# Attention phase: moving the low-half subtraction of selected score tiles wholly onto GpSimd, with VectorE only signalling for them

A Trainium2 kernel in raw Bass, reviewed for correctness before it was run.

## The reference

~~~python
import numpy as np
import jax
import jax.numpy as jnp
def _softmax(x, axis=-1):
    return jax.nn.softmax(x, axis=axis)
def _gelu(x):
    return jax.nn.gelu(x, approximate=True)
def _silu(x):
    return jax.nn.silu(x)
def _sigmoid(x):
    return jax.nn.sigmoid(x)
def _layernorm(x, axis=-1, eps=1e-05):
    m = jnp.mean(x, axis=axis, keepdims=True)
    v = jnp.var(x, axis=axis, keepdims=True)
    return (x - m) / jnp.sqrt(v + eps)
def _scatter_add(tgt, idx, src, axis=0):
    return tgt.at[idx].add(src)
def _segment_sum(src, seg, n):
    return jax.ops.segment_sum(src, seg, n)
kernel_name = 'mk_adj_ffn_d1_adj_r2_ef4ee1'
def setup_inputs(seed: int=0):
    np.random.seed(seed)
    _w = jnp.asarray
    def _rec_inputs():
        import jax
        import jax.numpy as jnp
        _gk = jax.random.key(seed)
        x = -0.0005207 + 1.001 * jax.random.normal(jax.random.fold_in(_gk, 1), (3327, 128), jnp.float32)
        _a = jax.random.bernoulli(jax.random.fold_in(_gk, 2), 0.00120228, (3327, 3327))
        adj = _a.astype(jnp.int32)
        return (x, adj)
    x, adj = _rec_inputs()
    def _L0_gnn_setup():
        import jax, jax.numpy as jnp
        import numpy as np
        N, D, H = (4096, 128, 128)
        KEEP_RATIO = 0.5
        TEMP = 1.0
        COS_EPS = 0.0001
        NEG = -9000000000000000.0
        def _cos_normalize(x):
            n = jnp.linalg.norm(x, axis=-1, keepdims=True)
            return x / jnp.maximum(n, COS_EPS)
        key = jax.random.key(seed)
        k1, k2, k3, k4 = jax.random.split(key, 4)
        features = jax.random.normal(k1, (N, D), dtype=jnp.float32)
        adj = jax.random.randint(k2, (N, N), 0, 2, dtype=jnp.int32)
        Wq = jax.random.normal(k3, (H, D), dtype=jnp.float32) * 0.001
        Wk = jax.random.normal(k4, (H, D), dtype=jnp.float32) * 0.001
        return {'features': features, 'adj': adj, 'Wq': Wq, 'Wk': Wk}
    _L0_gnn_all = _L0_gnn_setup()
    _L0_gnn_in = {k: v for k, v in _L0_gnn_all.items() if k in ('Wq', 'Wk')}
    del _L0_gnn_all
    def _L0_ffn_setup():
        import jax, jax.numpy as jnp
        import numpy as np
        B, T, C = (64, 192, 128)
        NH, NKV = (4, 2)
        HD = C // NH
        NREP = NH // NKV
        NE, TOPK = (8, 2)
        HID = int(8 / 3 * C)
        EPS_RMS = 1e-06
        def _rope_tables(t_len):
            inv_freq = 1.0 / 10000.0 ** (np.arange(0, HD, 2, dtype=np.float32) / HD)
            t = np.arange(t_len, dtype=np.float32)
            freqs = np.outer(t, inv_freq)
            emb = np.concatenate([freqs, freqs], axis=-1)
            return (jnp.asarray(np.cos(emb)), jnp.asarray(np.sin(emb)))
        def _rotate_half(x):
            h = x.shape[-1] // 2
            return jnp.concatenate([-x[..., h:], x[..., :h]], axis=-1)
        def _rmsnorm(v, w):
            return v * jax.lax.rsqrt(jnp.mean(v * v, axis=-1, keepdims=True) + EPS_RMS) * w
        key = jax.random.key(seed)
        ks = jax.random.split(key, 10)
        s = lambda k, shape: jax.random.normal(k, shape, jnp.float32) * 0.02
        return {'x': jax.random.normal(ks[0], (B, T, C), jnp.float32), 'ln1_w': jnp.ones((C,), jnp.float32), 'ln2_w': jnp.ones((C,), jnp.float32), 'wq': s(ks[1], (NH * HD, C)), 'wk': s(ks[2], (NKV * HD, C)), 'wv': s(ks[3], (NKV * HD, C)), 'wo': s(ks[4], (C, C)), 'router_w': s(ks[5], (NE, C)), 'w1': s(ks[6], (NE, HID, C)), 'w2': s(ks[7], (NE, C, HID)), 'w3': s(ks[8], (NE, HID, C))}
    _L0_ffn_all = _L0_ffn_setup()
    _L0_ffn_in = {k: v for k, v in _L0_ffn_all.items() if k in ('ln1_w', 'ln2_w', 'wq', 'wk', 'wv', 'wo', 'router_w', 'w1', 'w2', 'w3')}
    del _L0_ffn_all
    return {'x': x, 'adj': adj, 'L0_gnn_Wq': _L0_gnn_in['Wq'], 'L0_gnn_Wk': _L0_gnn_in['Wk'], 'L0_ffn_ln1_w': _L0_ffn_in['ln1_w'], 'L0_ffn_ln2_w': _L0_ffn_in['ln2_w'], 'L0_ffn_wq': _L0_ffn_in['wq'], 'L0_ffn_wk': _L0_ffn_in['wk'], 'L0_ffn_wv': _L0_ffn_in['wv'], 'L0_ffn_wo': _L0_ffn_in['wo'], 'L0_ffn_router_w': _L0_ffn_in['router_w'], 'L0_ffn_w1': _L0_ffn_in['w1'], 'L0_ffn_w2': _L0_ffn_in['w2'], 'L0_ffn_w3': _L0_ffn_in['w3']}
def reference(x, adj, L0_gnn_Wq, L0_gnn_Wk, L0_ffn_ln1_w, L0_ffn_ln2_w, L0_ffn_wq, L0_ffn_wk, L0_ffn_wv, L0_ffn_wo, L0_ffn_router_w, L0_ffn_w1, L0_ffn_w2, L0_ffn_w3):
    import jax
    import jax.numpy as jnp
    def _L0_gnn_ref(features, adj, Wq, Wk):
        import jax, jax.numpy as jnp
        import numpy as np
        N, D, H = (4096, 128, 128)
        KEEP_RATIO = 0.5
        TEMP = 1.0
        COS_EPS = 0.0001
        NEG = -9000000000000000.0
        def _cos_normalize(x):
            n = jnp.linalg.norm(x, axis=-1, keepdims=True)
            return x / jnp.maximum(n, COS_EPS)
        Qn = _cos_normalize(features @ Wq.T)
        Kn = _cos_normalize(features @ Wk.T)
        raw_att = Kn @ Qn.T
        att = jnp.where(adj > 0, raw_att, NEG) * TEMP
        att = jax.nn.softmax(att, axis=1)
        prop_fea = att @ features
        adj_mask = (jnp.sum(adj, axis=1) > 0).astype(features.dtype)[:, None]
        prop_fea = adj_mask * prop_fea + (1.0 - adj_mask) * features
        return (1.0 - KEEP_RATIO) * prop_fea + KEEP_RATIO * features
    def _L0_ffn_ref(x, ln1_w, ln2_w, wq, wk, wv, wo, router_w, w1, w2, w3):
        import jax, jax.numpy as jnp
        import numpy as np
        B, T, C = (64, 192, 128)
        NH, NKV = (4, 2)
        HD = C // NH
        NREP = NH // NKV
        NE, TOPK = (8, 2)
        HID = int(8 / 3 * C)
        EPS_RMS = 1e-06
        def _rope_tables(t_len):
            inv_freq = 1.0 / 10000.0 ** (np.arange(0, HD, 2, dtype=np.float32) / HD)
            t = np.arange(t_len, dtype=np.float32)
            freqs = np.outer(t, inv_freq)
            emb = np.concatenate([freqs, freqs], axis=-1)
            return (jnp.asarray(np.cos(emb)), jnp.asarray(np.sin(emb)))
        def _rotate_half(x):
            h = x.shape[-1] // 2
            return jnp.concatenate([-x[..., h:], x[..., :h]], axis=-1)
        def _rmsnorm(v, w):
            return v * jax.lax.rsqrt(jnp.mean(v * v, axis=-1, keepdims=True) + EPS_RMS) * w
        Bx, Tx, Cx = x.shape
        h = _rmsnorm(x, ln1_w)
        q = (h @ wq.T).reshape(Bx, Tx, NH, HD).transpose(0, 2, 1, 3)
        k = (h @ wk.T).reshape(Bx, Tx, NKV, HD).transpose(0, 2, 1, 3)
        v = (h @ wv.T).reshape(Bx, Tx, NKV, HD).transpose(0, 2, 1, 3)
        cos, sin = _rope_tables(Tx)
        cos, sin = (cos[None, None], sin[None, None])
        q = q * cos + _rotate_half(q) * sin
        k = k * cos + _rotate_half(k) * sin
        k = jnp.repeat(k, NREP, axis=1)
        v = jnp.repeat(v, NREP, axis=1)
        scores = jnp.einsum('bhtd,bhsd->bhts', q, k) / jnp.sqrt(jnp.float32(HD))
        causal = jnp.tril(jnp.ones((Tx, Tx), dtype=bool))
        scores = jnp.where(causal[None, None], scores, jnp.float32(-1e+30))
        att = jax.nn.softmax(scores, axis=-1)
        y = jnp.einsum('bhts,bhsd->bhtd', att, v).transpose(0, 2, 1, 3).reshape(Bx, Tx, Cx)
        x = x + y @ wo.T
        flat = _rmsnorm(x, ln2_w).reshape(-1, Cx)
        probs = jax.nn.softmax(flat @ router_w.T, axis=-1)
        tp, ti = jax.lax.top_k(probs, TOPK)
        tp = tp / (jnp.sum(tp, axis=-1, keepdims=True) + 1e-09)
        weights = jnp.sum(tp[..., None] * jax.nn.one_hot(ti, NE, dtype=flat.dtype), axis=1)
        out = jnp.zeros_like(flat)
        for e in range(NE):
            hh = jax.nn.silu(flat @ w1[e].T) * (flat @ w3[e].T)
            out = out + weights[:, e:e + 1] * (hh @ w2[e].T)
        return x + out.reshape(Bx, Tx, Cx)
    x = x + _L0_gnn_ref(_layernorm(x, axis=-1), adj, L0_gnn_Wq, L0_gnn_Wk)
    x = x + _L0_ffn_ref(_layernorm(x, axis=-1)[None], L0_ffn_ln1_w, L0_ffn_ln2_w, L0_ffn_wq, L0_ffn_wk, L0_ffn_wv, L0_ffn_wo, L0_ffn_router_w, L0_ffn_w1, L0_ffn_w2, L0_ffn_w3)[0]
    return x
_drawn_inputs = setup_inputs
def setup_inputs(seed=0):
    import zlib
    import numpy as np
    out = dict(_drawn_inputs(seed))
    spreads = {'L0_ffn_ln1_w': (1.0, 0.6), 'L0_ffn_ln2_w': (1.0, 0.6)}
    factors = {'L0_gnn_Wq': 4.779,
     'L0_gnn_Wk': 4.739,
     'L0_ffn_wq': 8.0,
     'L0_ffn_wk': 8.0,
     'L0_ffn_wv': 8.0,
     'L0_ffn_wo': 8.0,
     'L0_ffn_router_w': 8.0,
     'L0_ffn_w1': 8.0,
     'L0_ffn_w2': 8.0,
     'L0_ffn_w3': 8.0}
    for name, (base, spread) in spreads.items():
        noise = np.random.default_rng([zlib.crc32(name.encode()), seed]).standard_normal(out[name].shape)
        drawn = base * np.exp(spread * noise) if base else spread * noise
        out[name] = jnp.asarray(drawn.astype(out[name].dtype))
    for name, factor in factors.items():
        out[name] = (out[name] * factor).astype(out[name].dtype)
    return out
~~~

## The kernel before

This version passed the check below.

Parts that the change does not touch are left out, as marked.

~~~python
from contextlib import ExitStack
import numpy as np
import concourse.bass as bass
from concourse import mybir
F32 = mybir.dt.float32
F16 = mybir.dt.float16
I32 = mybir.dt.int32
ALU = mybir.AluOpType
ACT = mybir.ActivationFunctionType
X = mybir.AxisListType.X
P = 128
NTOK = 3327
C = 128
NT = -(-NTOK // P)
NB = NT // 2
BT = 2 * P
TP = NT * P
NH, NKV, HD = 4, 2, 32
PC = 704
VW = 2 * HD + 1
NE = 8
HID = int(8 / 3 * C)
HC = -(-HID // P)
HW = HC * P
LN_EPS = 1e-5
RMS_EPS = 1e-6
COS_EPS = 1e-4
UNIT = 64.0
SCALE = float(HD) ** -0.5
FAR = -60000.0
LOWEST = -3.0e38
class Count:
# ... lines 33 to 36 left out
    def up(self, by=1):
        self.eng.reg_add(self.reg, self.reg, by)
    def now(self):
        return self.reg
def wait(eng, sem, value):
# ... lines 42 to 58 left out
def graph_ffn_program(nc, x, adj, w_small, w1, w3, w2, rope, tables, tables16, out):
    ctx = ExitStack()
    with ctx:
        def sb(name, shape, dt):
            return ctx.enter_context(nc.sbuf_tensor(name, shape, dt))
        def sem(name):
            return ctx.enter_context(nc.semaphore(name))
        X1 = sb("X1", [P, NT, C], F32)
        H1 = sb("H1", [P, NT, C + 1], F32)
        U = sb("U", [P, NT, C], F32)
# ... lines 69 to 120 left out
        EH = [tmp[:, 512 * k:512 * k + 512].bitcast(F16) for k in range(2)]
        EL = [tmp[:, 1024 + 512 * k:1536 + 512 * k].bitcast(F16) for k in range(2)]
        h_bytes = H1[:, :, :].rearrange("p t c -> p (t c)")
        E = [h_bytes[:, 1024 * k:1024 * k + 1024] for k in range(2)]
# ... lines 125 to 132 left out
        OT = sb("OT", [P, NKV, 512], F32)
# ... lines 134 to 136 left out
        LG = sb("LG", [P, NT, NE], F32)
        R = [sb(f"R{k}", [P, NT, NE], F32) for k in range(4)]
        GW = sb("GW", [P, NT, NE], F32)
        rs = sb("rs", [P, 6, NT], F32)
        ps = ctx.enter_context(nc.psum_tensor("ps", [P, 8, 512], F32))
# ... lines 142 to 161 left out
        e_full, eh_used = sem("e_full"), sem("eh_used")
        s_ready, e_ready, el_pool, el_dve, pv_done, ot_ready = map(sem, (
            "s_ready", "e_ready", "el_pool", "el_dve", "pv_done", "ot_ready"))
        w_halved = sem("w_halved")
        fh_done, fl_done, lg_done, lg_kept = map(sem, ("fh_done", "fl_done", "lg_done", "lg_kept"))
# ... lines 167 to 169 left out
        STACKS = 3 * NH + 3 * NKV
        STACKED = [(0, 4), (4, NB)]
        STORED = [(0, 7), (7, 11), (11, NB)]
        block = ctx.enter_context(nc.Block())
        P2N, P4N = NB, 2 * NB
        UN = 2 * NB
        RING = 2
# ... lines 177 to 197 left out
                    sp.dma_start(adj2[:, slot, k * hj:(k + 1) * hj, :],
                                 adj[i, :, k * hj:(k + 1) * hj, :]).then_inc(adj_in[k], 16)
            load_adj(0, 0)
            for k in range(2):
                sp.wait_ge(adj_in[k], 16)
            load_adj(1, 1)
            for i in range(2, NB):
                sp.wait_ge(g_masked, RING + NT * (i - 1))
                for k in range(2):
                    sp.wait_ge(adj_in[k], 16 * i)
                load_adj(i, i % 2)
            sp.wait_ge(g_masked, RING + NT * (NB - 1))
            sp.dma_start(rope_f, rope).then_inc(rope_in, 16)
            for part, (b0, b1) in enumerate(STACKED):
                sp.wait_ge(ql_done, b1)
                sp.wait_ge(qh_done, b1)
                for h in range(NH):
                    for row, half in ((1, QKh), (2, QKh), (3, QKl)):
                        sp.dma_start(Qs[32 * row:32 * row + 32, b0:b1, h, :],
                                     half[HD * h:HD * h + HD, 0, b0 * BT:b1 * BT]
                                     .rearrange("p (b t) -> p b t", t=BT)).then_inc(stacks_in[part], 16)
                for g in range(NKV):
                    for row, half in ((1, QKh), (2, QKl), (3, QKh)):
                        sp.dma_start(Ks[32 * row:32 * row + 32, g, b0 * BT:b1 * BT],
                                     half[HD * g:HD * g + HD, 1, b0 * BT:b1 * BT]).then_inc(stacks_in[part], 16)
            for part in range(len(STACKED)):
                sp.wait_ge(stacks_in[part], 16 * STACKS)
            sp.dma_start(W1f, w1).then_inc(w_in, 16)
            sp.dma_start(W3f, w3).then_inc(w_in, 16)
            sp.wait_ge(w_halved, 2 * NE)
            sp.dma_start(W2f, w2).then_inc(w2_in, 16)
            for n, (b0, b1) in enumerate(STORED):
                sp.wait_ge(acc_done, (NE - 2) * NB + 2 * b1)
                sp.dma_start(out[:, 2 * b0:2 * b1, :], U[:, 2 * b0:2 * b1, :]).then_inc(stored, 16)
            sp.wait_ge(stored, 16 * len(STORED))
        @block.gpsimd
        def _(pool):
            pool.memset(H1[:, :, C:C + 1], 1.0).then_inc(filled, 1)
            pool.memset(zero16[:, :], 0.0).then_inc(filled, 1)
            pool.memset(bias[:, 0:1], LN_EPS).then_inc(filled, 1)
            pool.memset(bias[:, 1:2], RMS_EPS).then_inc(filled, 1)
            pool.memset(V16[:, :, :, HD:HD + 1], 1.0).then_inc(filled, 1)
            def keep_h(i):
                pool.wait_ge(norm_ready, i + 1)
                pool.tensor_tensor(H1[:, bass.ts(i, 2), 0:C], nb_[:, :, :],
                                   ones.unsqueeze(1).to_broadcast([P, 2, C]), ALU.mult).then_inc(h_kept, 1)
            pool.wait_ge(tab_in, 32)
            with pool.Fori(0, NB) as i:
                keep_h(i)
            pool.memset(Ks[0:32, :, :], 0.0).then_inc(pool_step, 1)
            pool.wait_ge(pool_step, 1)
            pool.memset(Ks[0:NH, :, :], 1.0).then_inc(filled, 1)
            pool.memset(Qs[0:32, :, :, :], 0.0).then_inc(filled, 1)
            def rope_add(i):
                pool.wait_ge(rope_parts, i + 1)
                wait(pool, qh_done, i)
                pool.tensor_tensor(qr, ra, rb, ALU.add).then_inc(rope_sum, 1)
            def q_low(i):
                pool.wait_ge(qh_done, i + 1)
                pool.tensor_tensor(QKl[:, :, bass.ts(i, BT)], qr.rearrange("p (a t) -> p a t", a=2),
                                   QKh[:, :, bass.ts(i, BT)], ALU.subtract).then_inc(ql_done, 1)
                pool.wait_ge(ql_done, i + 1)
            skewed(pool, NB, [(1, q_low), (0, rope_add)])
            n = Count(pool, "tiles", 1)
            n_e = Count(pool, "tiles_e", 1 + RING)
            def e_low_pair():
                for u in range(2):
                    pool.wait_ge(e_ready, n_e.now())
                    pool.wait_ge(pv_done, n.now())
                    pool.tensor_tensor(EL[u][:, 0:PC], E[u][:, 0:PC], EH[u][:, 0:PC],
                                       ALU.subtract).then_inc(el_pool, 1)
                    n.up()
                    n_e.up()
            pool.sem_inc(el_pool, RING)
            e_low_pair()
            with pool.Fori(1, NB) as i:
                with pool.Fori(0, i + 1):
                    e_low_pair()
            pool.wait_ge(norm_ready, P4N + NB)
            pool.tensor_tensor(U[:, :, :], U[:, :, :], X1[:, :, :], ALU.add).then_inc(u_done, 1)
            def gated_rest(m, u):
                pool.wait_ge(gated_high, m + 1)
                wait(pool, y_done, m - 1)
                pool.tensor_tensor(hhl[u], hh_[u], hhh[u], ALU.subtract).then_inc(gated_low, 1)
            for u in range(2):
                gated_rest(u, u)
            with pool.Fori(1, NE // 2 * NB) as k:
                for u in range(2):
                    gated_rest(k * 2 + u, u)
        @block.scalar
        def _(act):
            def roots(n, eps):
                act.wait_ge(rt_ask, n)
                act.activation(stat[:, 2, :], stat[:, 1, :], ACT.Sqrt, bias=bias[:, eps:eps + 1]).then_inc(rt_done, 1)
            act.wait_ge(filled, 5)
            roots(1, 0)
            def turned_copy(i):
                act.wait_ge(turned, i + 1)
                wait(act, qk_done, i)
                act.activation(tb[:, :], ps[:, 0, 0:BT], ACT.Copy).then_inc(turned_read, 1)
            def qk_square(i):
                act.wait_ge(qk_done, i + 1)
                wait(act, sums_done, i)
                act.activation(sq, nat(i), ACT.Square).then_inc(qk_squared, 1)
            def qk_root(i):
                act.wait_ge(sums_done, i + 1)
                wait(act, qn_done, i)
                act.activation(ss4[:, 1, :], ss4[:, 0, :], ACT.Sqrt).then_inc(roots_done, 1)
            def qk_high(i):
                act.wait_ge(qn_turned, i + 1)
                act.activation(QKh[:, :, bass.ts(i, BT)], ps[:, 3, :].rearrange("p (a t) -> p a t", a=2),
                               ACT.Copy).then_inc(qkh_done, 1)
            skewed(act, NB, [(4, qk_high), (3, qk_root), (0, turned_copy), (1, qk_square)])
            def g_exps(m, u):
                act.wait_ge(g_scored, m + 1)
                act.wait_ge(g_masked, m + 1)
                act.activation(Eg[u], ps[:, u, 0:BT], ACT.Exp, scale=1.0 / (UNIT * UNIT)).then_inc(g_exp, 1)
            tables_loaded = 0
            def load_table(func):
                nonlocal tables_loaded
                act.activation(unused[:, tables_loaded:tables_loaded + 1], bias[:, 0:1], func).then_inc(table_in, 1)
                tables_loaded += 1
            load_table(ACT.Exp)
            act.sem_inc(g_exp, RING)
            with act.Fori(0, NB * NB) as k:
                for u in range(2):
                    g_exps(k * 2 + u, u)
            roots(2, 0)
            roots(3, 1)
            def q_turned(i):
                act.wait_ge(turned, P2N + i + 1)
                wait(act, proj_done, i)
                act.activation(tb[:, :], ps[:, 0, 0:BT], ACT.Copy, scale=ln1).then_inc(turned_read, 1)
            def v_high(i):
                act.wait_ge(proj_done, i + 1)
                act.activation(V16[:, bass.ts(i, 2), :, 0:HD], v_bank(i), ACT.Copy).then_inc(vh_done, 1)
            def q_high(i):
                act.wait_ge(rope_sum, i + 1)
                act.activation(QKh[:, :, bass.ts(i, BT)], qr.rearrange("p (a t) -> p a t", a=2),
                               ACT.Copy).then_inc(qh_done, 1)
            skewed(act, NB, [(3, q_high), (0, q_turned), (1, v_high)])
            load_table(ACT.Exp)
            n = Count(act, "act_tiles", 1)
            done = Count(act, "act_used", 0)
            def exp_pair():
                for u in range(2):
                    pair_of_banks = ps[:, 2 + 2 * u:4 + 2 * u, :].rearrange("p a c -> p (a c)")
                    act.wait_ge(s_ready, n.now())
                    act.wait_ge(el_pool, n.now())
                    act.wait_ge(el_dve, n.now())
                    act.activation(E[u], pair_of_banks, ACT.Exp, scale=SCALE).then_inc(e_full, 1)
                    act.wait_ge(eh_used, n.now())
                    act.activation(EH[u], pair_of_banks, ACT.Exp, scale=SCALE).then_inc(e_ready, 1)
                    n.up()
                done.up(2)
            def out_copy():
                act.wait_ge(pv_done, done.now())
                act.activation(OT[0:VW, :, :], ps[0:VW, 6:8, :], ACT.Copy).then_inc(ot_ready, 1)
            def attention_exps(i):
                exp_pair()
                out_copy()
                with act.Fori(0, i):
                    exp_pair()
            act.sem_inc(e_ready, RING)
            act.sem_inc(pv_done, RING)
            act.sem_inc(eh_used, RING)
            exp_pair()
            with act.Fori(1, NB - 1) as i:
# ... lines 366 to 398 left out
        def _(dve):
            own = Count(dve, "own", 0)
            def link(ins):
                ins.then_inc(dve_step, 1)
                own.up()
                dve.wait_ge(dve_step, own.now())
            def tile_of(v, i, t):
                return v[:, bass.ds(i * 2 + t, 1), :].rearrange("p a c -> p (a c)")
            def row_moments(mean, var):
                me, mo, ve, vo = (st6[:, :, k] for k in (1, 4, 2, 5))
                link(dve.tensor_tensor(mean, me, mo, ALU.add))
                link(dve.tensor_scalar(mean, mean, 0.5, None, ALU.mult))
                link(dve.tensor_tensor(stat[:, 6, :], me, mo, ALU.subtract))
                link(dve.scalar_tensor_tensor(out=stat[:, 6, :], in0=stat[:, 6, :], scalar=0.25,
                                              in1=stat[:, 6, :], op0=ALU.mult, op1=ALU.mult))
# ... lines 414 to 416 left out
            def one_over_root(n, dst):
                dve.sem_inc(rt_ask, 1)
                dve.wait_ge(rt_done, n)
                link(dve.reciprocal(dst, stat[:, 2, :]))
            MEAN, VAR, RSTD, RBOTH = stat[:, 0, :], stat[:, 1, :], stat[:, 3, :], stat[:, 4, :]
            def layernormed(dst, i, t, scale):
                return dve.tensor_scalar(dst, tile_of(X1, i, t), MEAN[:, bass.ds(i * 2 + t, 1)],
                                         scale[:, bass.ds(i * 2 + t, 1)], ALU.subtract, ALU.mult)
            with dve.Fori(0, NB // 2) as i:
                dve.wait_ge(x_in, 16)
# ... lines 427 to 456 left out
            def qk_low(i):
                dve.wait_ge(qkh_done, i + 1)
                dve.tensor_tensor(QKl[:, :, bass.ts(i, BT)], ps[:, 3, :].rearrange("p (a t) -> p a t", a=2),
                                  QKh[:, :, bass.ts(i, BT)], ALU.subtract).then_inc(qkl_done, 1)
            skewed(dve, NB, [(0, normalized), (3, qk_norm), (2, qk_sums), (4, qk_low)])
            def mask(m, u, adj_tile):
# ... lines 463 to 474 left out
            def shares_1(i):
                dve.wait_ge(g_prop, NT * (i + 1))
                link(dve.tensor_scalar(has, sums_of(i), 0.0, None, ALU.is_gt))
                link(dve.scalar_tensor_tensor(out=inv, in0=sums_of(i), scalar=1.0, in1=has, op0=ALU.add,
                                              op1=ALU.subtract))
            def shares_2(i):
                link(dve.reciprocal(inv, inv))
# ... lines 482 to 490 left out
            def x1_moments(i):
                dve.wait_ge(x1_done, (i + 1) * 2)
                for t in range(2):
                    dve.bn_stats(st6[:, bass.ds(i * 2 + t, 1), :].rearrange("p a c -> p (a c)"),
                                 tile_of(X1, i, t)).then_inc(stats_done, 1)
            dve.sem_inc(g_masked, RING)
            for k in range(2):
                dve.wait_ge(adj_in[k], 16)
# ... lines 499 to 526 left out
            shares_1(NB - 1)
            shares_2(NB - 1)
            for t in range(2):
                blend_1(NB - 1, t)
                blend_2(NB - 1, t)
            x1_moments(NB - 1)
            dve.wait_ge(stats_done, 2 * NT)
            row_moments(MEAN, VAR)
            one_over_root(2, RSTD)
            link(dve.tensor_tensor(VAR, VAR, RSTD, ALU.mult))
            link(dve.tensor_tensor(VAR, VAR, RSTD, ALU.mult))
            one_over_root(3, RBOTH)
            link(dve.tensor_tensor(RBOTH, RBOTH, RSTD, ALU.mult))
            def both_normalized(i):
                wait(dve, turned, P2N + i)
                for t in range(2):
                    ins = layernormed(nb_[:, t, :], i, t, RBOTH)
                ins.then_inc(norm_ready, 1)
                for t in range(2):
                    layernormed(tile_of(U, i, t), i, t, RSTD).then_inc(u_done, 1)
            def rope_halves(i):
                dve.wait_ge(proj_done, i + 1)
                wait(dve, rope_sum, i)
                for k, dst in ((0, ra), (1, rb)):
                    ins = dve.tensor_tensor(dst.rearrange("p (a t) -> p a t", a=2),
                                            qk_banks(i, k).rearrange("p (a t) -> p a t", a=2),
                                            rope_f[:, k, bass.ts(i, BT)].unsqueeze(1).to_broadcast([P, 2, BT]),
                                            ALU.mult)
                ins.then_inc(rope_parts, 1)
            def v_low(i):
                dve.wait_ge(vh_done, i + 1)
                dve.tensor_tensor(V16[:, bass.ts(i, 2), :, HD + 1:VW], v_bank(i),
                                  V16[:, bass.ts(i, 2), :, 0:HD], ALU.subtract).then_inc(v_done, 1)
            dve.wait_ge(rope_in, 16)
            skewed(dve, NB, [(0, both_normalized), (2, rope_halves), (2, v_low)])
            a = Count(dve, "a", 1)
            a_freed = Count(dve, "a_freed", RING)
            n = Count(dve, "tiles", 1)
            n_e = Count(dve, "tiles_e", 1 + RING)
            def a_bank(s):
                return ps[:, s, :]
            def chunk_max(j, t, diagonal=False):
                keys = P if diagonal and t == 0 else BT
                for g in range(NKV):
                    dve.wait_ge(a_ready, a.now())
                    dve.tensor_reduce(cm[:, t, 2 * g:2 * g + 2, bass.ds(j, 1)].rearrange("p h j -> p (h j)"),
                                      a_bank(g).rearrange("p (h k) -> p h k", h=2)[:, :, 0:keys], X, ALU.max
                                      ).then_inc(a_free, 1)
                    a.up()
                    a_freed.up()
            def block_max():
                dve.wait_ge(a_free, a_freed.now())
                link(dve.tensor_reduce(m8[:, :, :].rearrange("p t h -> p (t h)"),
                                       cm[:, :, :, :].rearrange("p t h j -> p (t h) j"), X, ALU.max))
                dve.sem_inc(m_ready, 1)
            def negated_max(i):
                for t in range(2):
                    dve.wait_ge(a_ready, a.now())
                    dve.tensor_tensor(Qs[0:NH, bass.ds(i, 1), :, t * P:t * P + P].rearrange("p a h t -> p (a h) t"),
                                      a_bank(t)[0:NH, 0:P].unsqueeze(1).to_broadcast([NH, NH, P]),
                                      negblk, ALU.mult).then_inc(a_free, 1)
                    a.up()
                    a_freed.up()
                dve.wait_ge(a_free, a_freed.now())
                dve.sem_inc(negm_done, 1)
            def e_low(u):
                dve.wait_ge(e_ready, n_e.now())
                dve.wait_ge(pv_done, n.now())
                dve.tensor_tensor(EL[u][:, PC:1024], E[u][:, PC:1024], EH[u][:, PC:1024],
                                  ALU.subtract).then_inc(el_dve, 1)
                n.up()
                n_e.up()
            out_own = [Count(dve, f"out_own{t}", 0) for t in range(2)]
            def attention_out(i, g):
                def step(t, ins):
                    ins.then_inc(out_step[t], 1)
                    out_own[t].up()
                z = [a_bank(t)[:, 0:2 * (C + 1)].rearrange("p (h c) -> p h c", h=2) for t in range(2)]
                for t in range(2):
                    dve.wait_ge(a_ready, a.now())
                    step(t, dve.reciprocal(zr[:, 2 * t:2 * t + 2], z[t][:, :, C:C + 1].rearrange("p h c -> p (h c)")))
                    a.up()
                for h in range(2):
                    for t in range(2):
                        dve.wait_ge(out_step[t], out_own[t].now())
                        ins = dve.scalar_tensor_tensor(out=tile_of(U, i, t), in0=z[t][:, h, 0:C],
                                                       scalar=zr[:, 2 * t + h:2 * t + h + 1], in1=tile_of(U, i, t),
                                                       op0=ALU.mult, op1=ALU.add)
                        step(t, ins)
                for t in range(2):
                    dve.wait_ge(out_step[t], out_own[t].now())
                    dve.sem_inc(a_free, 1)
                    a_freed.up()
                    if g == NKV - 1:
                        dve.bn_stats(st6[:, bass.ds(i * 2 + t, 1), :].rearrange("p a c -> p (a c)"),
                                     tile_of(U, i, t)).then_inc(stats_done, 1)
            dve.sem_inc(a_free, RING)
            dve.sem_inc(el_dve, RING)
            dve.sem_inc(gated, RING)
            link(dve.memset(cm[:, :, :, :], LOWEST))
            for t in range(2):
                chunk_max(0, t, diagonal=True)
            block_max()
            negated_max(0)
            for j in (1, 0):
                for t in range(2):
                    chunk_max(j, t, diagonal=j == 1)
            block_max()
            def attention_steps(j, after=False):
                for t in range(2):
                    if after:
                        chunk_max(j, t)
                    e_low(1 - t)
            def attention_block(i, after=True, negate=True, inner=None):
                if after:
                    chunk_max(i + 2, 0, diagonal=True)
                    chunk_max(i + 2, 1)
                e_low(0)
                if negate:
                    negated_max(i + 1)
                if after:
                    chunk_max(i + 1, 0)
                e_low(1)
                attention_out(i - 1, 0)
                if after:
                    chunk_max(i + 1, 1)
                e_low(0)
                attention_out(i - 1, 1)
                if inner:
                    inner()
                elif not (isinstance(i, int) and i == 1):
                    with dve.Fori(1, i) as j:
                        attention_steps(j, after)
                if after:
                    chunk_max(i, 0)
                    chunk_max(i, 1)
                e_low(1)
                if after:
                    chunk_max(0, 0)
                    chunk_max(0, 1)
                    block_max()
            chunk_max(2, 0, diagonal=True)
            chunk_max(2, 1)
            negated_max(1)
            e_low(0)
            chunk_max(1, 0)
            chunk_max(1, 1)
            e_low(1)
            chunk_max(0, 0)
            chunk_max(0, 1)
            block_max()
            attention_block(1)
            with dve.Fori(2, NB - 2) as i:
                attention_block(i)
            def in_halves(e, weights):
                for full, high, low in weights:
                    link(dve.tensor_copy(high[:, bass.ts(e, HW)], full[:, bass.ts(e, HW)]))
                    dve.tensor_tensor(low[:, bass.ts(e, HW)], full[:, bass.ts(e, HW)], high[:, bass.ts(e, HW)],
                                      ALU.subtract).then_inc(w_halved, 1)
            def weights_along():
                dve.wait_ge(w_in, 32)
                with dve.Fori(1, NE + 1) as j:
                    attention_steps(j)
                    in_halves(j - 1, ((W1f, W1h, W1l), (W3f, W3h, W3l)))
                with dve.Fori(NE + 1, NB - 2) as j:
                    attention_steps(j)
            def mean_squares():
                row_moments(MEAN, VAR)
                link(dve.tensor_tensor(MEAN, MEAN, MEAN, ALU.mult))
                link(dve.tensor_tensor(VAR, VAR, MEAN, ALU.add))
            def rms_normalized(i):
                wait(dve, turned, P4N + i)
                dve.tensor_tensor(nb_[:, :, :], U[:, bass.ts(i, 2), :],
                                  rows(RSTD[:, bass.ts(i, 2)], C), ALU.mult).then_inc(norm_ready, 1)
            def f_halves(i):
                dve.wait_ge(turned, P4N + i + 1)
                wait(dve, lg_done, i)
                link(dve.tensor_scalar(tb[:, :], ps[:, 0, 0:BT], ln2, None, ALU.mult))
                dve.sem_inc(turned_read, 1)
                dve.tensor_copy(F16h[:, bass.ts(i, BT)], tb[:, :]).then_inc(fh_done, 1)
                dve.wait_ge(fh_done, i + 1)
                dve.tensor_tensor(F16l[:, bass.ts(i, BT)], tb[:, :], F16h[:, bass.ts(i, BT)],
                                  ALU.subtract).then_inc(fl_done, 1)
            def keep_logits(i):
                dve.wait_ge(lg_done, i + 1)
                dve.tensor_copy(LG[:, bass.ts(i, 2), :], ps[:, 1, 0:2 * NE].rearrange("p (t e) -> p t e", t=2)
                                ).then_inc(lg_kept, 1)
            def normalized_along(j, e=None):
                b = j - 2
                if not isinstance(b, int):
                    keep_logits(b - 1)
                e_low(1)
                f_halves(b)
                e_low(0)
                rms_normalized(b + 1)
                if e is not None:
                    in_halves(e, ((W2f, W2h, W2l),))
            def w2_and_rows_along():
                dve.wait_ge(stats_done, 3 * NT - 2)
                mean_squares()
                dve.sem_inc(rt_ask, 1)
                dve.wait_ge(w2_in, 16)
                attention_steps(1)
                in_halves(0, ((W2f, W2h, W2l),))
                dve.wait_ge(rt_done, 4)
                link(dve.reciprocal(RSTD, stat[:, 2, :]))
                rms_normalized(0)
                normalized_along(2, 1)
                with dve.Fori(3, NE + 1) as j:
                    normalized_along(j, j - 1)
                with dve.Fori(NE + 1, NB - 1) as j:
                    normalized_along(j)
            attention_block(NB - 2, after=False, inner=weights_along)
            attention_block(NB - 1, after=False, negate=False, inner=w2_and_rows_along)
            keep_logits(NB - 4)
            f_halves(NB - 3)
# ... lines 743 to 761 left out
            link(dve.tensor_reduce(big, LG[:, :, :], X, ALU.max))
            dve.tensor_tensor(r[0][:, :, :], LG[:, :, :], rows(big, NE), ALU.subtract).then_inc(gate_ready, 1)
            gate(0, 0)
            gate(1, 1)
# ... lines 766 to 810 left out
            with dve.Fori(0, NB - 1) as i:
                expert_turn(NE // 2 - 1, i, True)
            expert_turn(NE // 2 - 1, NB - 1, False)
        @block.tensor
        def _(pe):
# ... lines 816 to 849 left out
            def g_clear(i, slot):
                wait(pe, x1_done, (i - 1) * 2)
                pe.matmul(g_bank(slot)[:, 0:2 * (C + 1)], zero16[:, 0:P], zero16[:, 0:2 * (C + 1)],
                          start=True, stop=False, skip_group_check=True)
            def g_propagate(slot, jt, u, m):
                pe.wait_ge(g_masked, m + 1 + RING)
                for t in range(2):
                    ins = pe.matmul(g_bank(slot)[:, t * (C + 1):(t + 1) * (C + 1)], Em[u][:, t * P:(t + 1) * P],
                                    H1[:, bass.ds(jt, 1), :].rearrange("p a c -> p (a c)"),
                                    start=False, stop=False, skip_group_check=True)
                ins.then_inc(g_prop, 1)
            def g_block(i, nxt):
                slot = i % 2 if isinstance(i, int) else pe.snap(i % 2)
                g_clear(i, slot)
                with pe.Fori(0, NB - 1) as j:
# ... lines 865 to 879 left out
            with pe.Fori(2, NB - 1) as i:
                g_block(i, True)
            g_block(NB - 1, False)
            def project(i):
                pe.wait_ge(turned_read, P2N + i + 1)
# ... lines 885 to 901 left out
            def a_task(u, fill):
                pe.wait_ge(a_free, a.now())
                fill(ps[:, u, :]).then_inc(a_ready, 1)
                a.up()
            def row_part(i, j, t, g, diagonal=False):
                def fill(bank):
                    if diagonal:
                        pe.matmul(bank, ident16, maskA[:, t, :], start=True, stop=False,
                                  skip_group_check=True)
                    for h in range(2):
# ... lines 912 to 917 left out
                a_task(g, fill)
            def row_chunk(i, j, t, diagonal=False):
                for g in range(NKV):
                    row_part(i, j, t, g, diagonal)
            def maxima(i):
                pe.wait_ge(m_ready, i + 1)
                for t in range(2):
                    a_task(t, lambda bank: pe.transpose(bank[0:NH, 0:P], m8[:, t, :], ident))
            def scores(i, j, u, diagonal=False):
                pe.wait_ge(e_ready, s.now())
                for g in range(NKV):
                    bank = ps[:, 2 + 2 * u + g, :]
# ... lines 930 to 932 left out
                    if diagonal:
                        ins = pe.matmul(bank, ident16, maskB[:, u, :], start=False, stop=True)
                ins.then_inc(s_ready, 1)
                s.up()
            def values(j, u, first=False, rows=None):
                for g, part in enumerate((EH, EL)):
                    if rows:
                        row_part(*rows[:3], g, *rows[3:])
                    if part is EH:
                        pe.wait_ge(e_ready, v.now())
                    else:
                        pe.wait_ge(el_pool, v.now())
                        pe.wait_ge(el_dve, v.now())
                    for k in range(NKV):
                        ins = pe.matmul(ps[0:VW, 6 + k, :],
                                        V16[:, bass.ds(j * 2 + u, 1), k, :].rearrange("p a c -> p (a c)"),
                                        part[u][:, k * 512:(k + 1) * 512], start=first and part is EH, stop=False,
                                        skip_group_check=True)
                    if part is EH:
                        ins.then_inc(eh_used, 1)
                ins.then_inc(pv_done, 1)
                v.up()
            def through_wo(g):
# ... lines 956 to 963 left out
            def first_scores(i):
                pe.wait_ge(negm_done, i + 1)
                scores(i, i, 0, diagonal=True)
            def attention_block(i, after=True, negate=True, inner=None):
                second = isinstance(i, int) and i == 1
                last = 0 if second else i - 2
                values(last, 0, second, (i + 2, i + 2, 0, True) if after else None)
                scores(i, i, 1, diagonal=True)
                values(last, 1, False, (i + 2, i + 2, 1, True) if after else None)
                scores(i, 0, 0)
                if negate:
                    maxima(i + 1)
                pe.wait_ge(ot_ready, i)
                values(i, 0, True, (i + 2, i + 1, 0) if after else None)
                scores(i, 0, 1)
                through_wo(0)
                values(i, 1, False, (i + 2, i + 1, 1) if after else None)
                through_wo(1)
                if inner:
                    inner()
                elif not second:
                    with pe.Fori(1, i) as j:
                        for u in range(2):
                            scores(i, j, u)
                            values(j - 1, u, False, (i + 2, j, u) if after else None)
                if after:
                    for t in range(2):
                        row_chunk(i + 2, i, t)
                if negate:
                    first_scores(i + 1)
                if after:
                    for t in range(2):
                        row_chunk(i + 2, 0, t)
# ... lines 997 to 1013 left out
            with pe.Fori(2, NB - 2) as i:
                pe.wait_ge(stacks_in[1], 16 * STACKS)
                attention_block(i)
            attention_block(NB - 2, after=False)
            def route(i):
                pe.wait_ge(turned_read, P4N + i + 1)
# ... lines 1020 to 1033 left out
            def rows_along():
                last_steps(1, False)
                last_steps(2, True)
                with pe.Fori(3, NB - 1) as j:
                    last_steps(j, True)
            attention_block(NB - 1, after=False, negate=False, inner=rows_along)
            for u in range(2):
                values(NB - 2, u)
# ... lines 1042 to 1084 left out
            for e2 in range(NE // 2):
                if e2 == 0:
                    expert_turn(0, 0, (0, 1))
                with pe.Fori(1 if e2 == 0 else 0, NB - 1) as i:
                    expert_turn(e2, i, (e2, i + 1))
                expert_turn(e2, NB - 1, (e2 + 1, 0) if e2 + 1 < NE // 2 else None)
def shape_tables():
    p = np.arange(P)[:, None]
# ... lines 1093 to 1096 left out
    rev = np.tile(np.arange(NE, 0, -1, dtype=np.float32), (P, 1))
    tables = np.concatenate([ident, np.ones((P, P), np.float32), negblk.reshape(P, -1), rev], axis=1)
    k = np.arange(BT)[None, :]
    mask_a = np.stack([np.tile(np.where(k <= t * P + p, 0.0, FAR), (1, 2)) for t in range(2)], axis=1)
    mask_b = np.stack([np.tile(np.where(k >= t * P + p, 0.0, FAR), (1, 2)) for t in range(2)], axis=1)
# ... lines 1102 to 1107 left out
    rope = np.stack([np.tile(cos, (P // HD, 1)), np.tile(sin, (P // HD, 1))], axis=1).astype(np.float32)
    return tables, tables16, rope
def kernel(x, adj, L0_gnn_Wq, L0_gnn_Wk, L0_ffn_ln1_w, L0_ffn_ln2_w, L0_ffn_wq, L0_ffn_wk, L0_ffn_wv,
# ... lines 1111 to 1136 left out
    arrays = {f"in_{k}": np.ascontiguousarray(v) for k, v in arrays.items()}
    nc = bacc.Bacc("TRN2", target_bir_lowering=False, num_devices=1)
    args = [nc.dram_tensor(k, v.shape, mybir.dt.from_np(v.dtype), kind="ExternalInput").ap()
            for k, v in arrays.items()]
    args.append(nc.dram_tensor("out", (P, NT, C), F32, kind="ExternalOutput").ap())
# ... lines 1142 to 1145 left out
~~~

## The change

The attention loop splits each exponential tile into an fp16 high half and an fp16 remainder, and the remainder's columns are shared between GpSimd (first 704) and VectorE (the rest). VectorE is crowded at the start of each query block, where it also does row maxima, the negated maximum and the output blend. The change gives GpSimd all 1024 columns for block 0 and for the first three tiles of blocks 1 to NB-3. For those tiles VectorE just increments `el_dve`, so the waits in ScalarE and TensorE stay as they are.

~~~diff
--- before.py
+++ after.py
@@ -259,21 +259,27 @@
                 pool.wait_ge(ql_done, i + 1)
             skewed(pool, NB, [(1, q_low), (0, rope_add)])
             n = Count(pool, "tiles", 1)
             n_e = Count(pool, "tiles_e", 1 + RING)
-            def e_low_pair():
+            def e_low_pair(*columns):
                 for u in range(2):
+                    pc = columns[u]
                     pool.wait_ge(e_ready, n_e.now())
                     pool.wait_ge(pv_done, n.now())
-                    pool.tensor_tensor(EL[u][:, 0:PC], E[u][:, 0:PC], EH[u][:, 0:PC],
+                    pool.tensor_tensor(EL[u][:, 0:pc], E[u][:, 0:pc], EH[u][:, 0:pc],
                                        ALU.subtract).then_inc(el_pool, 1)
                     n.up()
                     n_e.up()
             pool.sem_inc(el_pool, RING)
-            e_low_pair()
-            with pool.Fori(1, NB) as i:
+            e_low_pair(1024, 1024)
+            with pool.Fori(1, NB - 2) as i:
+                e_low_pair(1024, 1024)
+                e_low_pair(1024, PC)
+                with pool.Fori(1, i):
+                    e_low_pair(PC, PC)
+            for i in (NB - 2, NB - 1):
                 with pool.Fori(0, i + 1):
-                    e_low_pair()
+                    e_low_pair(PC, PC)
             pool.wait_ge(norm_ready, P4N + NB)
             pool.tensor_tensor(U[:, :, :], U[:, :, :], X1[:, :, :], ALU.add).then_inc(u_done, 1)
             def gated_rest(m, u):
                 pool.wait_ge(gated_high, m + 1)
@@ -588,13 +594,16 @@
                     a.up()
                     a_freed.up()
                 dve.wait_ge(a_free, a_freed.now())
                 dve.sem_inc(negm_done, 1)
-            def e_low(u):
-                dve.wait_ge(e_ready, n_e.now())
-                dve.wait_ge(pv_done, n.now())
-                dve.tensor_tensor(EL[u][:, PC:1024], E[u][:, PC:1024], EH[u][:, PC:1024],
-                                  ALU.subtract).then_inc(el_dve, 1)
+            def e_low(u, all_of_pool=False):
+                if all_of_pool:
+                    dve.sem_inc(el_dve, 1)
+                else:
+                    dve.wait_ge(e_ready, n_e.now())
+                    dve.wait_ge(pv_done, n.now())
+                    dve.tensor_tensor(EL[u][:, PC:1024], E[u][:, PC:1024], EH[u][:, PC:1024],
+                                      ALU.subtract).then_inc(el_dve, 1)
                 n.up()
                 n_e.up()
             out_own = [Count(dve, f"out_own{t}", 0) for t in range(2)]
             def attention_out(i, g):
@@ -640,18 +649,18 @@
             def attention_block(i, after=True, negate=True, inner=None):
                 if after:
                     chunk_max(i + 2, 0, diagonal=True)
                     chunk_max(i + 2, 1)
-                e_low(0)
+                e_low(0, after)
                 if negate:
                     negated_max(i + 1)
                 if after:
                     chunk_max(i + 1, 0)
-                e_low(1)
+                e_low(1, after)
                 attention_out(i - 1, 0)
                 if after:
                     chunk_max(i + 1, 1)
-                e_low(0)
+                e_low(0, after)
                 attention_out(i - 1, 1)
                 if inner:
                     inner()
                 elif not (isinstance(i, int) and i == 1):
@@ -667,12 +676,12 @@
                     block_max()
             chunk_max(2, 0, diagonal=True)
             chunk_max(2, 1)
             negated_max(1)
-            e_low(0)
+            e_low(0, True)
             chunk_max(1, 0)
             chunk_max(1, 1)
-            e_low(1)
+            e_low(1, True)
             chunk_max(0, 0)
             chunk_max(0, 1)
             block_max()
             attention_block(1)
~~~

## The check

The check is the build for the chip, then a run in the instruction-level simulator with its race detector on. The run must end, and the outputs must be finite and agree with the reference within bounds. The ways it can end:

A. it passes
B. a data race: two accesses to the same memory (SBUF, PSUM or DRAM) that nothing orders, a PSUM bank conflict among them
C. a semaphore race: a wait that different increments can meet, or an increment or clear that is not ordered with a wait and can change what the wait sees
D. deadlock or hang: instructions wait on each other for ever, whether the build finds the cycle, the simulator stops, or the run times out
E. NaN or inf turns up in an output or on the way
F. wrong values: finite, but they differ from the reference by more than the check allows
G. a read of memory that was never written or still holds another tile's data, or an access out of bounds
H. the build refuses the kernel: no space, an operand or instruction that the hardware rules do not allow, or a check of the builder such as low-precision accumulation
I. the chip stops the program with an error

## The review, before the run

NT is 26 and NB is 13. Block i has i+1 key pairs, or 2(i+1) tiles.

**Tile-by-tile agreement of the two engines.** VectorE takes block 0 as `e_low(0, True)`, `e_low(1, True)`. GpSimd takes it as `e_low_pair(1024, 1024)`.

For a block with `after=True`, VectorE runs three `e_low(.., after)` calls, for tiles u=0, 1, 0. It then runs 2(i-1) ordinary tiles in `attention_steps` and one ordinary `e_low(1)`. GpSimd runs (1024,1024), (1024,PC), then i-1 pairs of (PC,PC). Both total 2(i+1), and the fourth tile is shared on both sides.

`after=True` covers block 1 and `dve.Fori(2, NB - 2)`, so blocks 1 to 10. `pool.Fori(1, NB - 2)` covers the same blocks. Blocks 11 and 12 are shared throughout on both engines.

**`el_dve` counting.** Every `e_low` call still adds exactly one, after the preset of `RING` = 2. VectorE alone increments it, so the k-th increment still stands for tile k.

The danger is a sequencer `dve.sem_inc(el_dve, 1)` overtaking the completion increment of an earlier `tensor_tensor`. The only such boundary is the last `e_low(1)` of a block before the next block's `e_low(0, True)`. Between them stands `block_max()`, whose `link(dve.tensor_reduce(...))` waits for a later VectorE instruction. The earlier subtraction is therefore finished. `a_free` already mixes `then_inc` and `sem_inc` in this manner in `attention_out`, in the version that passed.

**EL buffers.** GpSimd now writes columns PC:1024, which VectorE wrote two tiles earlier. It waits `pv_done >= n`, and TensorE reached that only after its own `el_dve` and `el_pool` waits. The reverse handover, GpSimd full tile to VectorE tail, is held by the same `pv_done` wait in the ordinary `e_low`. TensorE's read is held by `el_pool`.

**E and EH buffers.** GpSimd reads all of E and EH after `e_ready`. ScalarE rewrites E only after `el_pool` and `el_dve`, so early `el_dve` increments uncover nothing: VectorE does not read those tiles.

**First use of the tail columns by GpSimd.** `e_ready >= 3` implies finished scores, the first part of the stacks and `ql_done`. The earlier tenants of `tmp` should therefore be finished, although its layout is not fully shown.

**VectorE running ahead.** `m8` is rewritten only after `negated_max` has seen `a_ready` from `maxima`. `cm` is private to VectorE. PSUM banks 0 and 1 stay under `a_ready` and `a_free`. Later weight work comes after ordinary `e_low` waits in block 11. Removing waits adds no cycle.

**Shapes and numerics.** EL and EH hold 1024 fp16 and E holds 1024 fp32, so `0:1024` is in bounds. The arithmetic is unchanged.

**Least trusted place.** In `with pool.Fori(1, i):`, the first outer trip has i=1, which is a loop of zero trips with a register bound. Every other loop shown has at least one trip. VectorE peels `attention_block(1)` and skips its inner loop.

If `Fori` tested only at the bottom, GpSimd would run an extra pair in block 1 and its widths would slip by two tiles. Block 2's first tiles would keep stale tails, and both engines would write one tile's tail. At the end GpSimd would wait for an `e_ready` value that never comes.

The peeling also mirrors TensorE, where block 1 differs for other reasons, and GpSimd's block 0 was already peeled without need. So the peeling does not prove a bottom-tested loop. A counted loop over a register range most plausibly tests before entry, but no line shown closes this point.

Chances: A 71%, B 7%, C 4%, D 12%, E 1%, F 3%, G 1%, H 1%, I 0%.

Forecast: A

## The result

The version failed with a data race.

~~~text
RaceCondition: Single-core race (core 0)
WRITE(tmp) without proper synchronization with prior op WRITE(tmp) which is Pool instruction #74, but this WRITE is only synchronized with Pool instructions through #72.
Prior Instruction I-275 :  PL TensorTensor wait:S[pv_done]>=R[Pool_tiles] out=[dt.float16@tmp_set+3072:[[8192, 128], [1, 1024]]] in=[dt.float32@H1_set+1024:[[3354, 128], [1, 1024]], dt.float16@tmp_set+1024:[[8192, 128], [1, 1024]]] op=AluOpType.subtract  update:S[el_pool]++1
Current Instruction I-2117 : DVE TensorTensor wait:S[pv_done]>=R[DVE_tiles] out=[dt.float16@tmp_set+3776:[[8192, 128], [1, 320]]] in=[dt.float32@H1_set+1728:[[3354, 128], [1, 320]], dt.float16@tmp_set+1728:[[8192, 128], [1, 320]]] op=AluOpType.subtract  update:S[el_dve]++1
~~~

## The repair

A later version passed the same check. Against the failing version:

~~~diff
--- before.py
+++ after.py
@@ -265,19 +265,21 @@
                     pc = columns[u]
                     pool.wait_ge(e_ready, n_e.now())
                     pool.wait_ge(pv_done, n.now())
                     pool.tensor_tensor(EL[u][:, 0:pc], E[u][:, 0:pc], EH[u][:, 0:pc],
                                        ALU.subtract).then_inc(el_pool, 1)
                     n.up()
                     n_e.up()
             pool.sem_inc(el_pool, RING)
             e_low_pair(1024, 1024)
-            with pool.Fori(1, NB - 2) as i:
+            e_low_pair(1024, 1024)
+            e_low_pair(1024, PC)
+            with pool.Fori(2, NB - 2) as i:
                 e_low_pair(1024, 1024)
                 e_low_pair(1024, PC)
                 with pool.Fori(1, i):
                     e_low_pair(PC, PC)
             for i in (NB - 2, NB - 1):
                 with pool.Fori(0, i + 1):
                     e_low_pair(PC, PC)
             pool.wait_ge(norm_ready, P4N + NB)
             pool.tensor_tensor(U[:, :, :], U[:, :, :], X1[:, :, :], ALU.add).then_inc(u_done, 1)
~~~

## Why

**The fault.** It lies in these lines of GpSimd:

`with pool.Fori(1, NB - 2) as i:`
`with pool.Fori(1, i):`
`e_low_pair(PC, PC)`

On the first outer trip i is 1, so the inner range is empty. The runs show that the inner body is nevertheless executed there. The simplest reading is that `Fori` executes its body once before it tests.

**The slip.** Block i has 2(i+1) tiles, so block 1 is tiles 3 to 6 and block 2 is tiles 7 to 12. GpSimd does tiles 3, 4 and 5 at 1024 columns and tile 6 at `PC`. The extra pair then takes tiles 7 and 8 at `PC`. GpSimd's block 2 now begins at tile 9: tiles 9, 10 and 11 are full width and tile 12 is `PC`.

VectorE skips its own inner loop in block 1, so it does not slip. In block 2 it only signals for tiles 7, 8 and 9, and subtracts columns 704 to 1023 for tiles 10, 11 and 12.

Two things follow.
- Tiles 7 and 8 get no tail from either engine.
- Tiles 10 and 11 get their tail from both engines.

The same happens in each later block up to block 10. A block's first tile number is odd, so its fourth tile has u=1, and that tile is the first to be written twice.

**The message.** GpSimd's write starts at fp16 element 3072 and is 1024 long, which is all of `EL[1]`. VectorE's write starts at 3776 = 3072 + 704 and is 320 long, which is the tail of `EL[1]`. With a slip of two tiles this is the fourth-tile case.

Both subtractions of tile n wait `pv_done >= n`. With the preset of `RING` = 2, that vouches for tiles up to n-2 only. This fits "only synchronized with Pool instructions through #72" against a prior #74 two subtractions later, in the same buffer. Nothing orders the two engines within one tile, because they were meant to write disjoint columns.

**The repair.** It writes block 1's two calls out and starts the outer loop at `pool.Fori(2, NB - 2)`. The inner loop then always has at least one trip. Were an empty `Fori` skipped, both versions would execute the same GpSimd tiles. The repaired version passes, so the removed i=1 trip decides the matter.

This is a cure: GpSimd's widths again match VectorE's signals tile by tile, so the stale tails go as well as the double write. All three changed lines belong to it. The `e_low(u, all_of_pool=False)` side is untouched.

**Not settled.** The body of `Fori` is not printed, so a single extra trip is inferred. Slips of two and of four tiles would both give a double write in `EL[1]`, but with four the first tile to be written twice would be in `EL[0]`. The block in which #74 falls is not settled either, because the numbering of Pool instructions cannot be counted out. What the failing version would do after the race was not run.

## On a chip

By the code, harm is to be expected, though no chip run is shown: the stream that slips would have TensorE multiply the first two tiles of blocks 2 to 10 with a stale low-half tail. GpSimd would also ask for 184 tiles where 182 exist, so it would wait on an `e_ready` value that the printed increments never reach. The reported double write taken alone stores the same difference from both engines, so the slip behind it does the damage.

## The review in hindsight

The review found the exact place and named it least trusted, then decided it the wrong way. The step was: "A counted loop over a register range most plausibly tests before entry, but no line shown closes this point." That is an assumption about the builder, and the forecast of A rested on it.

The code held stronger evidence than the review allowed. It set the peeling aside because it "mirrors TensorE, where block 1 differs for other reasons". In VectorE's `attention_block` the only code that depends on i being the integer 1 is `elif not (isinstance(i, int) and i == 1):`, which guards precisely `dve.Fori(1, i)`. Calling `attention_block(1)` before `dve.Fori(2, NB - 2)` serves nothing else there. Together with the review's own remark that "Every other loop shown has at least one trip", this made an empty `Fori` a construct with no precedent in the printed lines of the passing version.

Its conditional trace was nearly right, but it said both engines would write "one tile's tail" where two tiles per block are hit. It also gave the larger chance to D at 12% and only 7% to B. By its own trace the double write falls in block 2, long before the final wait that cannot be met.

## What to carry to other kernels

When a nested loop's bound is the outer loop's register, work out the smallest trip count; if it is zero, do not rely on the body being skipped, but peel that trip as the repair does. If another engine already peels or guards the same loop, ask what the guard is for before leaving it out. When two engines split a tile by columns and the split varies by tile, list tile number against width on both engines for the first few blocks. A slip then shows as a column range written twice or not at all, even where every semaphore count still agrees.
